# A change to a kernel

A Trainium2 kernel in raw Bass. Each change is traced through the code before it is run; then its result is given, and at the end why.

## The inputs

From the reference program:

~~~python
kernel_name = 'mk_decoder_postln_d1_seqx_r8_e7f242'
~~~

The reference program's inputs, by name, type and shape:

~~~text
x: float32 [32, 128, 128]
ctx_1024: float32 [32, 77, 128]
L0_attn_Wq: float32 [128, 128]
L0_attn_bq: float32 [128]
L0_attn_Wk: float32 [128, 128]
L0_attn_bk: float32 [128]
L0_attn_Wv: float32 [128, 128]
L0_attn_bv: float32 [128]
L0_attn_Wo: float32 [128, 128]
L0_attn_bo: float32 [128]
L0_xattn_W_Q: float32 [16, 128, 64]
L0_xattn_W_K: float32 [16, 128, 64]
L0_xattn_W_V: float32 [16, 128, 64]
L0_xattn_W_O: float32 [1024, 128]
L0_ffn_Wr: float32 [128, 8]
L0_ffn_W1: float32 [8, 128, 512]
L0_ffn_b1: float32 [8, 512]
L0_ffn_W2: float32 [8, 512, 128]
L0_ffn_b2: float32 [8, 128]
~~~

## The kernel

This version passes the check below. Parts that the changes do not touch are left out, as marked.

~~~python
from collections import namedtuple
from contextlib import ExitStack
import concourse.bass as bass
from concourse import mybir
ALU = mybir.AluOpType
ACT = mybir.ActivationFunctionType
AX = mybir.AxisListType
F32 = mybir.dt.float32
# ... lines 9 to 14 stand in the diff
KEYS = 77
HEADS = 16
DK = 64
HK = HEADS * KEYS
CH = -(-HK // P)
HKP = CH * P
E = 8
F = 512
FC = F // P
EPS = 1e-5
SELF_SCALE = -1.0 / 8.0
CROSS_SCALE = 1.0 / 8.0
ROW = P + E
RING_BANKS = 4
PHASES = 4
KEYS_MAIN = 64
KEYS_REST = KEYS - KEYS_MAIN
REST = 8 * KEYS_REST
GROUPS = [(0, 4), (4, 8), (8, CH)]
def early_heads(phase):
    return range(0, 8) if phase % 2 == 0 else range(8, 16)
def units_of(phase):
    units = [(("P2T", 1, g), "post") for g in range(3)]
    units += [("QK", "prep"), ("V", "prep"), (("AV2", 1), "post")]
    if phase == 0:
        units += [(("rest first", u), "first pair") for u in range(4)] + [(("VO first", u), "first pair") for u in range(4)]
    units += [(("VO", u), "values") for u in range(2)]
    if phase == 3:
        units += [(("A", h), "A first") for h in range(8)]
    heads = [(("A", h), "A even" if phase % 2 == 0 else "A odd") for h in early_heads(phase)]
    units += heads[0:3] + [(("P2T", 0, g), "cross") for g in range(3)] + [("x2T", "post")]
    units += heads[3:6] + [(("AV2", 0), "cross")]
    if phase in (1, 2):
        units += [(("rest", u), "rest 1" if phase == 1 else "rest 2") for u in range(2 * phase - 2, 2 * phase)]
    units += heads[6:8] + [(("VO", u), "values") for u in range(2, 4)] + [("LG", "post")]
    while len(units) % RING_BANKS:
        units.append((("none", len(units)), None))
    return units
def runs(stage, q):
    if stage == "prep":
        return -1 <= q < PAIRS - 1
    if stage == "cross":
        return 0 <= q < PAIRS
    if stage == "post":
        return 1 <= q <= PAIRS
    if stage == "ahead":
        return q % 2 == 0 and -2 <= q < PAIRS - 2
    if stage == "main keys":
        return -2 <= q < PAIRS - 2
    if stage == "A first":
        return q == -1
    if stage == "A even":
        return q % 2 == 0 and 0 <= q < PAIRS - 2
    if stage == "A odd":
        return q % 2 == 1 and -1 <= q < PAIRS - 2
    if stage == "values":
        return 0 <= q < PAIRS - 1
    if stage == "first pair":
        return q == 0
    if stage == "rest 1":
        return q % PHASES == 1 and 1 <= q < PAIRS - 4
    if stage == "rest 2":
        return q % PHASES == 2 and 2 <= q < PAIRS - 4
    return False
UNITS = [units_of(phase) for phase in range(PHASES)]
SLOT = [{name: k for k, (name, _) in enumerate(units)} for units in UNITS]
A_SLOT = (0, 1, 0, 2)
At = namedtuple("At", "p first nth turn")
TOKENS = B * P
TOPK = max(4, -(-2 * TOKENS // E))
SB = TOPK // P
NONE = float(TOKENS)
VALUES_BY_DVE = (1,)
FIRST_HEADS_BY_DVE = (1, 3, 5, 7)
# ... lines 89 to 94 stand in the diff
    return 2 * (ROUNDS - 1 - r) - NBIT
LEFTS = sum(answer_shift(r) > 0 for r in range(ROUNDS))
def shifted_four(r):
    k = answer_shift(r)
    v = FOUR << k & 0xFFFFFFFF if k >= 0 else FOUR >> -k
    return v - (1 << 32) if v >> 31 else v
def clip(n, most):
    return max(0, min(n, most)) if isinstance(n, int) else n
def bank_of(at, name):
    return SLOT[at.first % PHASES][name] % RING_BANKS
def step_before(at):
    return At(at.p - 1, at.first - 1, None, at.turn)
def fills_before(at, name):
    bank = bank_of(at, name)
    phase = at.first % PHASES
    total = sum(runs(stage, q) for q in range(-2, at.first) for k, (_, stage) in enumerate(UNITS[q % PHASES])
                if k % RING_BANKS == bank)
    total += sum(runs(stage, at.first) for k, (_, stage) in enumerate(UNITS[phase][:SLOT[phase][name]])
                 if k % RING_BANKS == bank)
    if at.turn is not None:
        each = sum(runs(stage, q) for q in range(1, 1 + PHASES) for k, (_, stage) in enumerate(UNITS[q % PHASES])
                   if k % RING_BANKS == bank)
        total = each * at.turn + total
    return total
def by_act(c):
    return 2 if c == B // 4 - 1 else 4 - (c % 2 == 0)
def wait(eng, sem, count):
    if isinstance(count, int) and count <= 0:
        return
    eng.wait_ge(sem, count)
def wait_apart(eng, sem, count, passed):
    wait(eng, sem, count)
    if not isinstance(count, int):
        eng.sem_inc(passed, 1)
def attention_steps(eng, step):
    def at(p, first, nth, turn=None):
        step(At(p, first, nth, turn))
    for p in range(-2, 1):
        at(p, p, (p + 1) // 2)
    with eng.Fori(0, (PAIRS - 4) // PHASES) as i:
        for k in range(1, 1 + PHASES):
            at(PHASES * i + k, k, 2 * i + (k + 1) // 2, i)
    for p in range(PAIRS - 3, PAIRS + 1):
        at(p, p, (p + 1) // 2)
def decoder_layer(nc, x, ctx_1024, ctx_rest, WqWkWo, Wv, bqkv, bo, W_Q, W_K, W_V, W_O, Wr, W1, b1, W2, b2, out):
    ctx = ExitStack()
    with ctx:
        def sb(name, shape, dt=F32):
            return ctx.enter_context(nc.sbuf_tensor(name, shape, dt))
        def sem(name):
            return ctx.enter_context(nc.semaphore(name))
        PS = ctx.enter_context(nc.psum_tensor("PS", [P, 8, 512], F32))
        ring = [PS[:, 3 + k, :] for k in range(RING_BANKS)]
        small = PS[:, 7, :]
        ident = sb("ident", [P, P])
        ones = sb("ones", [P, P])
        mhalf = sb("mhalf", [P, 2])
        wv = sb("wv", [P, P])
        brow = sb("brow", [1, P + E * P])
        bcol = sb("bcol", [P, 3])
        bq = sb("bq", [P, 1])
        shared1 = sb("shared1", [P, 3 * SB * ROW])
        xg = shared1[:, :].rearrange("p (b s n) -> p b s n", b=3, s=SB)
        won = sb("won", [P, HEADS // 2, P])
        wT = sb("wT", [P, 3, P])
        wvo = sb("wvo", [P, 2, P])
        wheadsT = sb("wheadsT", [P, 3, HEADS // 2, P])
        with ExitStack() as attention:
            def part(name, shape, dt=F32):
                return attention.enter_context(nc.sbuf_tensor(name, shape, dt))
            halves = [part(f"heads_{k}", [P, 2 * HEADS, P], F32R) for k in ("hi", "lo")]
            cT = [part(f"cT_{k}", [P, 4 * KEYS], F32R) for k in ("hi", "lo")]
            cmain = [part(f"cmain_{k}", [P, 2, 2 * KEYS_MAIN], F32R) for k in ("hi", "lo")]
            VOeven = part("VOeven", [P, 2 * HKP])
        MT = [t[:, 0:HEADS, :] for t in halves]
        NN = [t[:, HEADS:2 * HEADS, :] for t in halves]
        fin = sb("fin", [P, B, P])
        w1 = sb("w1", [P, E, F])
        w2 = sb("w2", [P, E, FC, P])
        wr = sb("wr", [P, E])
        b1T = sb("b1T", [P, E * FC])
        b2b = sb("b2b", [P, E, P])
        xboth = [sb(f"xboth{k}", [P, 2, 2, P]) for k in range(2)]
        xin = [t[:, 0, :, :] for t in xboth]
        xT = [t[:, 1, :, :] for t in xboth]
        cin = sb("cin", [P, 4 * KEYS])
        crin = sb("crin", [P, REST])
        crest = [sb(f"crest_{k}", [P, REST], F32R) for k in ("hi", "lo")]
        stage = sb("stage", [REST, 2, 4 * P])
        xbo = sb("xbo", [P, 2, P])
        qT = sb("qT", [P, 2, P])
        kT = sb("kT", [P, 2, P])
        vs = sb("vs", [P, 2, P])
        smin = sb("smin", [P, 2])
        pself = sb("pself", [P, 2, P])
        ssum = sb("ssum", [P, 2])
        srcp = sb("srcp", [P, 2])
        pselfT = sb("pselfT", [P, 2, P])
        st1 = sb("st1", [P, 2, 6])
        mv1 = sb("mv1", [P, 2, 2])
        ve1 = sb("ve1", [P, 2])
        rs1 = sb("rs1", [P, 2])
        x1 = [sb(f"x1_{k}", [P, 2, P]) for k in range(2)]
        x1T = sb("x1T", [P, 2, P])
        shared3 = sb("shared3", [P, FC * TOPK + TOKENS])
        A = shared3[:, 0:6 * HK].rearrange("p (b n) -> p b n", b=6)
        hid = shared3[:, 0:FC * TOPK].rearrange("p (c t) -> p c t", c=FC)
        landed = shared3[:, FC * TOPK:FC * TOPK + TOKENS].rearrange("p (b d) -> p b d", b=B)
        VO = [t.rearrange("p (e c d) -> p e c d", e=2, c=CH)
              for t in (VOeven[:, :], shared1[:, 0:2 * HKP])]
        pc = sb("pc", [P, 2, HK])
        onehot = pc[:, :, :].rearrange("p e n -> p (e n)")[:, 0:B * P // 2].bitcast(BF16).rearrange(
            "p (b s) -> p b s", b=B)
        pn = sb("pn", [P, 2, HKP])
        ye = pn[:, :, :].rearrange("p e n -> p (e n)")[:, 0:2 * TOPK].rearrange("p (b s d) -> p b s d", b=2, s=SB)
        pT = sb("pT", [P, 2, HKP])
        xeT = pT[:, 0, 0:TOPK]
        first_rest = pT[0:REST, 1, 0:8 * P].rearrange("p (u n) -> p u n", u=2)
        cmax = sb("cmax", [P, 2, HEADS])
        csum = sb("csum", [P, 2, HEADS])
        crcp = sb("crcp", [P, 2, HEADS])
        r2 = sb("r2", [P, 2, P])
        st2 = sb("st2", [P, 2, 6])
        mv2 = sb("mv2", [P, 2, 2])
        ve2 = sb("ve2", [P, 2])
        rs2 = sb("rs2", [P, 2])
        x2 = [sb(f"x2_{k}", [P, 2, P]) for k in range(2)]
        x2T = sb("x2T", [P, 2, P])
        logits = sb("logits", [P, B, E])
        gates = sb("gates", [P, B, E])
        gmax = sb("gmax", [P, B])
# ... lines 226 to 231 stand in the diff
        groupi = sb("groupi", [P, P], I32)
        passed = sb("passed", [P, 3 + 4])
        npassed = sb("npassed", [P, 1])
        nextpat = sb("nextpat", [P, 4], I32)
        three = sb("three", [P, 4], I32)
        shifts = sb("shifts", [P, ROUNDS], I32)
        pattern = sb("pattern", [P, ROUNDS + 1, 4], I32)
        cand = sb("cand", [P, 2, 4], I32)
        thr8 = sb("thr8", [E, E])
        thrb = sb("thrb", [P, E])
        before = sb("before", [P, P], BF16)
        beforef = sb("beforef", [P, P])
        onesb = sb("onesb", [P, P], BF16)
        keep = sb("keep", [P, E, 2 * B])
        taken = sb("taken", [P, E, 2, B], BF16)
        totals = sb("totals", [P, 2 * E * B])
        slot = sb("slot", [P, E, 2, B])
        slot2 = sb("slot2", [P, E, 2, B])
        sloti = sb("sloti", [P, E, B], I32)
        slotlo = sb("slotlo", [P, E, B], I32)
        slothi = sb("slothi", [P, E, B], I32)
        iota = sb("iota", [P, P], I32)
        iotab = sb("iotab", [P, B], I32)
        iotap = sb("iotap", [P, 1], I32)
        pcol = sb("pcol", [P, 1])
        hot8 = sb("hot8", [P, B, SB], BF16)
        tokens = sb("tokens", [P, B, SB, 2], BF16)
        idx = sb("idx", [P, E, SB], I32)
        zeros = sb("zeros", [P, 2 * P])
        stf = sb("stf", [P, B, 6])
        mvf = sb("mvf", [P, B, 2])
        vef = sb("vef", [P, B])
        rsf = sb("rsf", [P, B])
        nmf = sb("nmf", [P, B])
        self_in = sem("self_in")
        heads_in = [sem(f"heads_in{k}") for k in range(3)]
        wo_in = sem("wo_in")
        wv_in = sem("wv_in")
        small_in = sem("small_in")
        route_in = sem("route_in")
        x_in = [sem(f"x_in{k}") for k in range(2)]
        c_in = sem("c_in")
        consts = sem("consts")
        setup_full = sem("setup_full")
        setup_dve = sem("setup_dve")
        setup_act = sem("setup_act")
        full = [sem(f"ring_full{k}") for k in range(RING_BANKS)]
        free = [sem(f"ring_free{k}") for k in range(RING_BANKS)]
        ct_hi = sem("ct_hi")
        ct_lo = sem("ct_lo")
        cmain_done = sem("cmain_done")
        passed_pool = sem("passed_pool")
        cr_in = sem("cr_in")
        cr_hi = sem("cr_hi")
        cr_lo = sem("cr_lo")
        rest_out = sem("rest_out")
        rest_in = [sem(f"rest_in{k}") for k in range(2)]
        self_full = sem("self_full")
        self_free = sem("self_free")
        s2_full = sem("s2_full")
        s2_free = sem("s2_free")
        cmax_done = sem("cmax_done")
        cexp_done = sem("cexp_done")
        csum_done = sem("csum_done")
        crcp_done = sem("crcp_done")
        pn_done = sem("pn_done")
        smin_done = sem("smin_done")
        bq_done = sem("bq_done")
        sexp_done = sem("sexp_done")
        srcp_done = sem("srcp_done")
        xbo_done = sem("xbo_done")
        ln1_steps = sem("ln1_steps")
        ln2_steps = sem("ln2_steps")
        r2_done = sem("r2_done")
        var1 = sem("var1")
        rstd1 = sem("rstd1")
        var2 = sem("var2")
        rstd2 = sem("rstd2")
        x1_done = sem("x1_done")
        x2_done = sem("x2_done")
        stored = [sem(f"stored{k}") for k in range(2)]
        passed_dve = sem("passed_dve")
        passed_sp = sem("passed_sp")
        chain = sem("chain")
        attended = sem("attended")
        w1_in = sem("w1_in")
        w2_in = sem("w2_in")
        g_sub = sem("g_sub")
        g_exp = sem("g_exp")
        gates_done = sem("gates_done")
        late_full = sem("late_full")
        group_done = sem("group_done")
# ... lines 324 to 329 stand in the diff
        thrb_full = sem("thrb_full")
        taken_done = sem("taken_done")
        prefix_full = sem("prefix_full")
        onehot_done = sem("onehot_done")
        tokens_done = sem("tokens_done")
        list_full = sem("list_full")
        idx_done = sem("idx_done")
        gathered = [[sem(f"gathered{b}_{h}") for h in range(SB)] for b in range(3)]
        xeT_full = sem("xeT_full")
        xeT_done = sem("xeT_done")
        hid_full = sem("hid_full")
        hid_done = sem("hid_done")
        ye_full = sem("ye_full")
        ye_added = sem("ye_added")
        ye_done = sem("ye_done")
        cleared = sem("cleared")
        scattered = [sem(f"scattered{k}") for k in range(2)]
        fin_x = sem("fin_x")
        landed_in = [sem(f"landed_in{c}") for c in range(B // 4)]
        landed_added = sem("landed_added")
        last_by_pool = sem("last_by_pool")
        fin_var = sem("fin_var")
        fin_rstd = sem("fin_rstd")
        fin_shifted = sem("fin_shifted")
        fin_done = sem("fin_done")
        fin_pool = sem("fin_pool")
        fin_dve = sem("fin_dve")
        out_done = sem("out_done")
        table = nc.dram_tensor("table", [TOKENS, ROW], F32, kind="Internal").ap()
        spread = [nc.dram_tensor(f"spread{e}", [TOKENS, P], F32, kind="Internal").ap() for e in range(E)]
        rest = nc.dram_tensor("rest", [PAIRS // PHASES, 2 * PHASES, HEADS, KEYS_REST, P], F32, kind="Internal").ap()
        rest_pairs = rest.rearrange("r (q e) (c h) k d -> (r q) (h k) e c d", e=2, c=2)
        to_clear = [t.rearrange("(q p e) d -> q p (e d)", q=PAIRS, p=P) for t in spread]
        def ring_wait_free(eng, at, name):
            wait(eng, free[bank_of(at, name)], fills_before(at, name))
        def ring_wait_full(eng, at, name):
            wait(eng, full[bank_of(at, name)], fills_before(at, name) + 1)
        def ring_wait_copied(eng, at, name):
            wait(eng, free[bank_of(at, name)], fills_before(at, name) + 1)
        HID_BANKS = (5, 6)
        CONSTS = 21
        SETUP = [("M", g) for g in range(4)] + [("fold", 0)] + [("N", g) for g in range(4)]
        SETUP_BANK = [0, 1, 2, 0, 1, 2, 0, 1, 2]
        FOLD = SETUP.index(("fold", 0))
        N_FIRST = FOLD + 1
        def setup_wait_copied(eng, k):
            if k in DVE_UNITS:
                eng.wait_ge(setup_dve, DVE_UNITS.index(k) + 1)
            else:
                eng.wait_ge(setup_act, ACT_UNITS.index(k) + 1)
        def setup_copy(k, copy):
            kind, g = SETUP[k]
            src = PS[:, SETUP_BANK[k], :]
            if kind == "fold":
                copy(wvo[:, :, :].rearrange("p a b -> p (a b)"), src[:, 0:2 * P], 1.0)
            else:
                hi, lo = [t.rearrange("p (b i a) d -> p b a i d", a=2, i=4)[:, g // 2, g % 2, :, :]
                          for t in (MT if kind == "M" else NN)]
                copy((hi, lo), src.rearrange("p (i d) -> p i d", d=P), CROSS_SCALE if kind == "M" else 1.0)
        ACT_UNITS = list(range(len(SETUP)))
        DVE_UNITS = [k for k, (kind, _) in enumerate(SETUP) if kind in "MN"]
        def values_pair(at):
            return (at.first + 1) % 2
        def heads_by_dve(at, h):
            return at.first == -1 and h % 8 in FIRST_HEADS_BY_DVE
        def head_copy(at, h, copy):
            name = ("A", h)
            odd = A_SLOT[(at.first // 2 * 2 + 3) % PHASES]
            if at.first % 2:
                odd = A_SLOT[(at.first + 2) % PHASES]
            src = ring[bank_of(at, name)][:, 0:4 * KEYS].rearrange("p (q e k) -> p q e k", q=2, e=2)
            dst = A.rearrange("p (s e) n -> p s e n", e=2)[:, 0:3:odd, :, h * KEYS:(h + 1) * KEYS]
            if odd == 1:
                dst = A.rearrange("p (s e) n -> p s e n", e=2)[:, 0:2, :, h * KEYS:(h + 1) * KEYS]
            copy(name, dst, src)
        def halves_of(at, name, copy):
            kind, u = name
# ... lines 407 to 521 left out
        def y_bank(e, h, s):
            if e == E - 1:
                return PS[:, (1, 2, 3, 4)[s], h * P:(h + 1) * P]
            return PS[:, 1 + h, s * P:(s + 1) * P]
# ... lines 526 to 648 left out
        def _(act):
# ... lines 650 to 654 left out
            def set_up(dst, src, scale):
                if isinstance(dst, tuple):
                    dst = dst[0]
                act.activation(dst, src, ACT.Copy, scale=scale).then_inc(setup_act, 1)
# ... lines 659 to 663 left out
            def copy(at, name, dst, src):
                ring_wait_full(act, at, name)
                act.activation(dst, src, ACT.Copy).then_inc(free[bank_of(at, name)], 1)
            def step(at):
# ... lines 668 to 682 left out
                def copy_half(name, src, dst, last):
                    if not last:
                        ring_wait_full(act, at, name)
                    i = act.activation(dst, src, ACT.Copy)
# ... lines 687 to 695 left out
                def x1_transposed():
                    wait(act, self_full, 4 * (p + 1) + 4)
                    act.activation(x1T[:, :, :].rearrange("p e t -> p (e t)"), small[:, 0:2 * P],
                                   ACT.Copy).then_inc(self_free, 1)
# ... lines 700 to 705 left out
                def self_pT():
                    wait(act, self_full, 4 * (p + 1) + 2)
                    act.activation(pselfT[:, :, :].rearrange("p e t -> p (e t)"), small[:, 0:2 * P],
                                   ACT.Copy).then_inc(self_free, 1)
# ... lines 710 to 721 left out
                def rest_keys(n):
                    wait(act, cr_in, 16 * n)
                    act.activation(crest[0][:, :], crin[:, :], ACT.Copy).then_inc(cr_hi, 1)
                if first == -1:
                    queries_copy()
                    set_up_units(0, N_FIRST)
                    self_exp()
                    own_values_copy()
                    heads_copy(range(0, 4))
                    self_pT()
                    heads_copy(range(4, 8))
                    set_up_units(N_FIRST, N_FIRST + 3)
                    heads_copy(range(8, 12))
                    set_up_units(N_FIRST + 3, len(SETUP))
                    rest_keys(1)
                    heads_copy(range(12, 16))
                    x1_transposed()
                    return
                prep, cross, post = runs("prep", first), runs("cross", first), runs("post", first)
                values = runs("values", first)
                heads = runs("A even", first) or runs("A odd", first)
                if post:
                    cross_pT(1)
                if prep:
                    queries_copy()
                    own_values_copy()
                if first == 0:
                    rest_copy(("rest first", 0))
                if cross:
                    cross_exp(0)
                if first == 0:
                    rest_copy(("rest first", 2))
                if runs("ahead", first):
                    wait(act, c_in, 16 * (nth + 2))
                    act.activation(cT[0][:, :], cin[:, :], ACT.Copy).then_inc(ct_hi, 1)
                if runs("rest 1", first):
                    rest_keys(turn + 2)
                if first == 0:
                    self_exp()
                    for u in range(3):
                        halves_of(at, ("VO first", u), copy_half)
                if values:
                    values_copy(0)
                    values_copy(1)
                if prep and first:
                    self_exp()
                if heads:
                    heads_copy(mine[0:3])
                if prep and cross:
                    self_pT()
                if cross:
                    cross_pT(0)
                if post:
                    copy(at, "x2T", x2T[:, :, :].rearrange("p e t -> p (e t)"), bank("x2T")[:, 0:2 * P])
                if cross:
                    cross_exp(1)
                if heads:
                    heads_copy(mine[3:6])
                for u in range(4):
                    if runs("rest 1" if u < 2 else "rest 2", first):
                        if u % 2 == 0:
                            wait(act, rest_out, 16 * 4 * PHASES * (turn + 1) + 16 * PHASES * u)
                        rest_copy(("rest", u))
                if heads:
                    heads_copy(mine[6:8])
                if prep:
                    x1_transposed()
                if values:
                    values_copy(2)
                    values_copy(3)
                if post:
                    logits_copy()
                if first == 0:
                    act.wait_ge(rest_out, 16 * 4 * PHASES)
                if first == PAIRS - 1:
                    act.wait_ge(g_sub, 1)
                    act.activation(gates[:, 0:B - 4, :], gates[:, 0:B - 4, :], ACT.Exp).then_inc(g_exp, 1)
            act.wait_ge(small_in, 16 * 2)
            act.activation(bq[:, :], bcol[:, 0:1], ACT.Copy, scale=SELF_SCALE).then_inc(bq_done, 1)
# ... lines 801 to 806 stand in the diff
            def copy_rows(e, h):
                act.wait_ge(xeT_full, 2 * e + h + 1)
                act.activation(xeT[:, 512 * h:512 * h + 512], PS[:, 3 + h, :], ACT.Copy).then_inc(xeT_done, 1)
            for e in range(E):
                copy_rows(e, 0)
                if 0 < e < E - 1:
                    copy_rows(e, 1)
                for n in range(2 * FC):
                    h, c = divmod(n, FC)
                    if e in (0, E - 1) and n == FC:
                        copy_rows(e, 1)
                    act.wait_ge(hid_full, 2 * FC * e + n + 1)
                    act.activation(hid[:, c, 512 * h:512 * h + 512], PS[:, HID_BANKS[(2 * FC * e + n) % len(HID_BANKS)], :], ACT.Gelu,
                                   bias=b1T[:, FC * e + c:FC * e + c + 1]).then_inc(hid_done, 1)
            for c in range(B // 4):
                act.wait_ge(fin_shifted, c + 1)
                for b in range(4 * c, 4 * c + by_act(c)):
                    act.activation(fin[:, b, :], fin[:, b, :], ACT.Identity, bias=nmf[:, b:b + 1],
                                   scale=rsf[:, b:b + 1]).then_inc(fin_done, 1)
        @block.vector
        def _(dve):
            dve.wait_ge(consts, 9)
            for r in range(ROUNDS + 1):
                shift = max(2 * (ROUNDS - 1 - r), 0)
                if r == 0:
                    i = dve.tensor_scalar(pattern[:, r, :], three[:, :], shift, None, ALU.logical_shift_left)
                elif r < ROUNDS:
                    i = dve.tensor_scalar(pattern[:, r, :], three[:, :], shift, shifted_four(r - 1),
                                          ALU.logical_shift_left, ALU.bitwise_xor)
                else:
                    i = dve.tensor_scalar(pattern[:, r, :], three[:, :], 0, shifted_four(r - 1),
                                          ALU.bitwise_and, ALU.bitwise_xor)
            i.then_inc(chain, 1)
            dve.wait_ge(consts, 13)
            dve.tensor_scalar(groupi[:, :], groupi[:, :], E - 1, None, ALU.bitwise_and).then_inc(chain, 1)
            dve.wait_ge(chain, 2)
            dve.tensor_scalar(group[:, :], groupi[:, :], 0.0, None, ALU.is_equal).then_inc(group_done, 1)
            def set_up(dst, src, scale):
                if isinstance(dst, tuple):
                    dve.scalar_tensor_tensor(out=dst[1], in0=src, scalar=scale, in1=dst[0].bitcast(F32),
                                             op0=ALU.mult, op1=ALU.subtract).then_inc(setup_dve, 1)
                else:
                    dve.tensor_copy(dst, src).then_inc(setup_dve, 1)
            def set_up_units(first, last):
                for k in DVE_UNITS:
                    if first <= k < last:
                        dve.wait_ge(setup_full, k + 1)
                        if k in DVE_UNITS:
                            dve.wait_ge(setup_act, ACT_UNITS.index(k) + 1)
                        setup_copy(k, set_up)
            links = [2]
            def link(i):
                links[0] += 1
                i.then_inc(chain, 1)
                dve.wait_ge(chain, links[0])
            def gates_shifted(a, z):
                link(dve.tensor_reduce(gmax[:, a:z], logits[:, a:z, :], AX.X, ALU.max))
                dve.tensor_tensor(gates[:, a:z, :], logits[:, a:z, :], gmax[:, a:z].unsqueeze(2).to_broadcast([P, z - a, E]),
                                  ALU.subtract).then_inc(g_sub, 1)
            def gates_divided(a, z):
                dve.wait_ge(g_exp, 1 if a == 0 else 2)
                link(dve.tensor_reduce(gsum[:, a:z], gates[:, a:z, :], AX.X, ALU.add))
                link(dve.reciprocal(grcp[:, a:z], gsum[:, a:z]))
                dve.tensor_tensor(gates[:, a:z, :], gates[:, a:z, :], grcp[:, a:z].unsqueeze(2).to_broadcast([P, z - a, E]),
                                  ALU.mult).then_inc(gates_done, 1)
            def step(at):
                p, first, nth, turn = at
                parity, phase = first % 2, first % PHASES
                def second_norm(q, e, par, earlier):
                    wait(dve, rstd2, 2 * q + e + 1)
                    wait(dve, stored[par], 16 * earlier)
                    dve.tensor_scalar(x2[par][:, e, :], r2[:, e, :], mv2[:, e, 0:1], rs2[:, e:e + 1],
                                      ALU.subtract, ALU.mult).then_inc(x2_done, 1)
                def cross_max(e):
                    wait(dve, s2_full, 2 * p + e + 1)
                    s = PS[:, 0:3, :].rearrange("p a b -> p (a b)")[:, 0:HK].rearrange("p (h k) -> p h k", h=HEADS)
                    dve.tensor_reduce(cmax[:, e, :], s, AX.X, ALU.max).then_inc(cmax_done, 1)
                def cross_sub(e):
                    wait(dve, cmax_done, 2 * p + e + 1)
                    s = PS[:, 0:3, :].rearrange("p a b -> p (a b)")[:, 0:HK].rearrange("p (h k) -> p h k", h=HEADS)
# ... lines 887 to 939 left out
                    i = dve.tensor_copy(dst, src)
                    if last:
                        i.then_inc(free[bank_of(at, name)], 1)
                def self_min():
                    wait(dve, self_full, 4 * (p + 1) + 1)
                    dve.tensor_reduce(smin[:, :], small[:, 0:2 * P].rearrange("p (e k) -> p e k", e=2), AX.X,
                                      ALU.min).then_inc(smin_done, 1)
                def first_normed():
                    wait(dve, rstd1, p + 2)
                    for e in range(2):
                        dve.tensor_scalar(x1[1 - parity][:, e, :], small[:, e * P:(e + 1) * P], mv1[:, e, 0:1], rs1[:, e:e + 1],
                                          ALU.subtract, ALU.mult).then_inc(x1_done, 1)
                def rest_keys(n):
                    wait(dve, cr_hi, n)
                    dve.tensor_tensor(crest[1][:, :], crin[:, :], crest[0][:, :].bitcast(F32),
                                      ALU.subtract).then_inc(cr_lo, 1)
                if first == -1:
                    set_up_units(0, N_FIRST)
                    self_min()
                    heads_copy(range(0, 8))
                    first_norm()
                    set_up_units(N_FIRST, N_FIRST + 1)
                    first_normed()
                    set_up_units(N_FIRST + 1, N_FIRST + 3)
                    heads_copy(range(8, 12))
                    set_up_units(N_FIRST + 3, len(SETUP))
                    rest_keys(1)
                    heads_copy(range(12, 16))
                    return
                prep, cross, post = runs("prep", first), runs("cross", first), runs("post", first)
                if cross:
                    cross_max(0)
                    cross_sub(0)
                if first == 0:
                    for u in (1, 3):
                        name = ("rest first", u)
                        copy(name, rest_half(name), ring[bank_of(at, name)][0:REST, :])
                if cross:
                    cross_sum(0)
                if runs("ahead", first):
                    wait(dve, ct_hi, nth + 2)
                    dve.tensor_tensor(cT[1][:, :], cin[:, :], cT[0][:, :].bitcast(F32),
                                      ALU.subtract).then_inc(ct_lo, 1)
                if runs("rest 1", first):
                    rest_keys(turn + 2)
                if prep:
                    self_min()
                if post:
                    second_stats(p - 1, 1, 1 - parity)
                if runs("values", first):
                    for u in VALUES_BY_DVE if first else ():
                        halves_of(at, ("VO", u), copy_half)
                if cross:
                    cross_max(1)
                if post:
                    second_norm(p - 1, 1, 1 - parity, nth - 1)
                if first == PAIRS:
                    gates_divided(0, B - 4)
                if cross:
                    cross_sub(1)
                if first == 0:
                    halves_of(at, ("VO first", 3), copy_half)
                    halves_of(at, ("VO", 1), copy_half)
                if prep:
                    first_norm()
                if cross:
                    cross_sum(1)
                if first == PAIRS - 1:
                    ring_wait_copied(dve, At(PAIRS - 2, PAIRS - 2, None, None), "LG")
                    gates_shifted(0, B - 4)
                if prep:
                    first_normed()
                if cross:
                    second_stats(p, 0, parity)
                    second_norm(p, 0, parity, nth - parity)
            attention_steps(dve, step)
# ... lines 1016 to 1033 stand in the diff
                                       accum_out=npassed[:, :]))
                link(dve.scalar_tensor_tensor(
                    out=cand[:, (r + 1) % 2, :], in0=npassed[:, :].bitcast(I32).to_broadcast([P, 4]),
                    scalar=shifts[:, r:r + 1], in1=nextpat[:, :],
                    op0=ALU.logical_shift_left if r < LEFTS else ALU.logical_shift_right, op1=ALU.bitwise_xor))
            dve.tensor_scalar(thr8[:, :], ident[0:E, 0:E], cand[0:E, ROUNDS % 2, 3:4].bitcast(F32), None,
                              ALU.mult).then_inc(thr8_done, 1)
            dve.wait_ge(thrb_full, 1)
            link(dve.tensor_copy(thrb[:, :], PS[:, 1, 8:8 + E]))
            g = gates[:, :, :].rearrange("p b e -> p e b")
            t = thrb[:, :].unsqueeze(2).to_broadcast([P, E, B])
            def take(a, z):
                dve.tensor_tensor(taken[:, a:z, 0, :], g[:, a:z, :], t[:, a:z, :], ALU.is_gt)
                dve.tensor_tensor(taken[:, a:z, 1, :], g[:, a:z, :], t[:, a:z, :], ALU.is_equal).then_inc(taken_done, 1)
            def slots(a, z):
                dve.wait_ge(prefix_full, 1 if a == 0 else 2)
                earlier, whole = [PS[:, 4, 2 * B * k:2 * B * (k + 1)] if a == 0 else PS[:, 2 + k, 2 * B * a:2 * B * z]
                                  for k in range(2)]
                flat = "p e a b -> p (e a b)"
                part = slice(2 * B * a, 2 * B * z)
                link(dve.tensor_tensor_scan(totals[:, part], keep[:, :, :].rearrange("p n b -> p (n b)")[:, part],
                                            whole, 0.0, ALU.mult, ALU.add))
                link(dve.tensor_tensor(slot2[:, a:z, :, :].rearrange(flat), earlier, totals[:, part], ALU.add))
                link(dve.scalar_tensor_tensor(out=slot[:, a:z, :, :].rearrange(flat),
                                              in0=slot2[:, a:z, :, :].rearrange(flat), scalar=-NONE,
                                              in1=taken[:, a:z, :, :].rearrange(flat), op0=ALU.add, op1=ALU.mult))
                link(dve.scalar_tensor_tensor(out=sloti[:, a:z, :], in0=slot[:, a:z, 0, :], scalar=NONE,
                                              in1=slot[:, a:z, 1, :], op0=ALU.add, op1=ALU.add))
                dve.tensor_scalar(slotlo[:, a:z, :], sloti[:, a:z, :], P - 1, None, ALU.bitwise_and)
                link(dve.tensor_scalar(slothi[:, a:z, :], sloti[:, a:z, :], 7, None, ALU.logical_shift_right))
            def one_hots(e):
                if e:
                    dve.wait_ge(list_full, e)
                link(dve.tensor_tensor(hot8[:, :, :], slothi[:, e, :].unsqueeze(2).to_broadcast([P, B, SB]),
                                       iota[:, 0:SB].unsqueeze(1).to_broadcast([P, B, SB]), ALU.is_equal))
                dve.tensor_tensor(tokens[:, :, :, 0], hot8[:, :, :],
                                  iotab[:, :].unsqueeze(2).to_broadcast([P, B, SB]), ALU.mult)
                dve.tensor_scalar(tokens[:, :, :, 1], hot8[:, :, :], pcol[:, 0:1], None, ALU.mult).then_inc(tokens_done, 1)
                for q in range(4):
                    b = B // 4 * q
                    dve.tensor_tensor(onehot[:, b:b + B // 4, :], columns.unsqueeze(1).to_broadcast([P, B // 4, P]),
                                      slotlo[:, e, b:b + B // 4].unsqueeze(2).to_broadcast([P, B // 4, P]),
                                      ALU.is_equal).then_inc(onehot_done, 1)
            def make_idx(e):
                dve.wait_ge(list_full, e + 1)
                with nc.allow_low_precision(reason="numbers of tokens are whole and below 2 ** 24"):
                    dve.tensor_reduce(idx[:, e, :], PS[:, 7, 0:2 * SB].rearrange("p (s a) -> p s a", a=2), AX.X,
                                      ALU.add).then_inc(idx_done, 1)
            def last_results():
                e = E - 1
                dve.wait_ge(scattered[e % 2], 16 * SB * (e // 2))
                for n in range(SB):
                    dve.wait_ge(ye_full, blocks_through(e, n))
                    y = y_bank(e, n // 4, n % 4)
                    dve.tensor_tensor(y, y, b2b[:, e, :], ALU.add).then_inc(ye_added, 1)
                    dve.wait_ge(ye_added, blocks_through(e, n))
                    dve.wait_ge(gathered[e % 3][n], 16 * (e // 3 + 1))
                    dve.tensor_scalar(ye[:, e % 2, n, :], y, xg[:, e % 3, n, P + e:P + e + 1], None,
                                      ALU.mult).then_inc(ye_done, 1)
            def results(e, h):
                if e >= 2:
                    dve.wait_ge(scattered[e % 2], 16 * SB * (e // 2))
                dve.wait_ge(ye_full, 2 * e + h + 1)
                y = PS[:, 1 + h, :].rearrange("p (s d) -> p s d", d=P)
                dve.tensor_tensor(y, y, b2b[:, e:e + 1, :].to_broadcast([P, 4, P]), ALU.add).then_inc(ye_added, 1)
                dve.wait_ge(ye_added, 2 * e + h + 1)
                for s in range(4 * h, 4 * h + 4):
                    dve.wait_ge(gathered[e % 3][s], 16 * (e // 3 + 1))
                dve.tensor_tensor(ye[:, e % 2, 4 * h:4 * h + 4, :], y,
                                  xg[:, e % 3, 4 * h:4 * h + 4, P + e:P + e + 1].to_broadcast([P, 4, P]),
                                  ALU.mult).then_inc(ye_done, 1)
            def add_landed(e, first, last):
                if e == 0 and first == 0:
                    dve.wait_ge(fin_x, 16)
                for c in range(first, last):
                    dve.wait_ge(landed_in[c], 16 * (e + 1))
                    if e:
# ... lines 1111 to 1142 left out
            for c in range(B // 4):
                if c in LAST_BY_POOL:
                    dve.wait_ge(last_by_pool, LAST_BY_POOL.index(c) + 1)
                else:
                    dve.wait_ge(landed_in[c], 16 * E)
                    link(dve.tensor_tensor(fin[:, 4 * c:4 * c + 4, :], fin[:, 4 * c:4 * c + 4, :],
# ... lines 1149 to 1151 left out
                link(i)
                for b in range(4 * c, 4 * c + 4):
                    i = dve.bn_aggr(mvf[:, b, :], stf[:, b, :])
                link(i)
# ... lines 1156 to 1165 left out
        def _(pe):
            pe.wait_ge(consts, 2)
            def keep_warm(n, bank=7):
                for _ in range(n):
                    pe.matmul(PS[:, bank, 0:P], ones[:, :], ones[:, :], start=True, stop=True)
            keep_warm(WARM)
            pe.wait_ge(consts, 4)
            def set_up_unit(k):
# ... lines 1174 to 1178 left out
                bank = PS[:, SETUP_BANK[k], :]
# ... lines 1180 to 1198 left out
            def step(at):
# ... lines 1200 to 1227 left out
                def cross_scores(e):
                    wait(pe, s2_free, 2 * p + e)
                    for n in range(3):
                        a, b = n * 512, min((n + 1) * 512, HK)
                        i = pe.matmul(PS[:, n, 0:b - a], x1T[:, e, :], A[:, 2 * A_SLOT[phase] + e, a:b], start=True, stop=True)
# ... lines 1233 to 1401 left out
            for g in range(2):
                i = pe.transpose(PS[:, 0, g * P:(g + 1) * P],
                                 gates[:, B // 2 * g:B // 2 * (g + 1), :].rearrange("p b e -> p (b e)"), ident[:, :])
            i.then_inc(gatesT_full, 1)
            pe.wait_ge(group_done, 1)
            for r in range(ROUNDS):
                pe.wait_ge(counted, r + 1)
                pe.matmul(PS[:, 1, 0:7], group[:, :], count[:, r % 2, :], start=True, stop=True).then_inc(summed, 1)
                if r < 2:
                    pe.matmul(PS[:, 5 + r, :], ones[0:1, :], brow[0:1, P + 512 * r:P + 512 * (r + 1)],
                              start=True, stop=True).then_inc(late_full, 1)
            pe.wait_ge(thr8_done, 1)
            pe.matmul(PS[:, 1, 8:8 + E], ones[0:E, :], thr8[:, :], start=True, stop=True).then_inc(thrb_full, 1)
            def prefix(a, z):
                pe.wait_ge(taken_done, 1 if a == 0 else 2)
                t = taken[:, a:z, :, :].rearrange("p e a b -> p (e a b)")
                earlier, whole = [PS[:, 4, 2 * B * k:2 * B * (k + 1)] if a == 0 else PS[:, 2 + k, 2 * B * a:2 * B * z]
# ... lines 1419 to 1422 left out
            def make_list(e):
# ... lines 1424 to 1426 left out
                for b in range(B):
                    if b % (B // 4) == 0:
                        pe.wait_ge(onehot_done, 4 * e + b // (B // 4) + 1)
                    i = pe.matmul(PS[:, 7, 0:2 * SB], onehot[:, b, :], tokens[:, b, :, :].rearrange("p s a -> p (s a)"),
                                  start=(b == 0), stop=(b == B - 1))
                i.then_inc(list_full, 1)
            def transpose_rows(e, h):
                if e:
                    pe.wait_ge(xeT_done, 2 * (e - 1) + h + 1)
                for s in range(4):
                    pe.wait_ge(gathered[e % 3][4 * h + s], 16 * (e // 3 + 1))
                    i = pe.transpose(PS[:, 3 + h, s * P:(s + 1) * P], xg[:, e % 3, 4 * h + s, 0:P], ident[:, :])
                i.then_inc(xeT_full, 1)
            def hidden(e, h):
                pe.wait_ge(xeT_done, 2 * e + h + 1)
                for c in range(FC):
# ... lines 1443 to 1445 left out
                    pe.matmul(PS[:, HID_BANKS[k % len(HID_BANKS)], :], w1[:, e, c * P:(c + 1) * P], xeT[:, 512 * h:512 * h + 512],
# ... lines 1447 to 1534 left out
~~~

## The check

Each version is built for the chip and then run in the instruction-level simulator with its race detector on. The run must end, and the outputs must be finite and agree with the reference within bounds. A version can fail by a data race, a semaphore race, a deadlock, NaN or inf, wrong values, a read of memory that it has not written, or a refusal by the build. The simulator fills memory that was never written with NaN and refuses most reads of bytes that still belong to an earlier tile.

## Change 1, to the kernel above

~~~diff
--- before.py
+++ after.py
@@ -9,6 +9,7 @@
 F32R = mybir.dt.float32r
 BF16 = mybir.dt.bfloat16
 I32 = mybir.dt.int32
+U16 = mybir.dt.uint16
 P = 128
 B = 32
 PAIRS = B // 2
@@ -89,6 +90,7 @@
 LAST_BY_POOL = (1, 3, 5)
 WARM = 12
 ROUNDS = 15
+UPPER_ROUNDS = 7
 FOUR = 0x40800000
 NBIT = 21
 def answer_shift(r):
@@ -226,6 +228,7 @@
         gsum = sb("gsum", [P, B])
         grcp = sb("grcp", [P, B])
         gatesT = sb("gatesT", [P, 2 * P])
+        gatesT_upper = sb("gatesT_upper", [P, 2 * P], BF16)
         above = sb("above", [P, 3, 2 * P], BF16)
         count = sb("count", [P, 2, 3 + 4], BF16)
         group = sb("group", [P, P], BF16)
@@ -324,6 +327,7 @@
         late_done = sem("late_done")
         gates_stored = sem("gates_stored")
         gatesT_full = sem("gatesT_full")
+        gatesT_copied = sem("gatesT_copied")
         counted = sem("counted")
         summed = sem("summed")
         thr8_done = sem("thr8_done")
@@ -801,6 +805,10 @@
             attention_steps(act, step)
             act.wait_ge(g_sub, 2)
             act.activation(gates[:, B - 4:B, :], gates[:, B - 4:B, :], ACT.Exp).then_inc(g_exp, 1)
+            act.wait_ge(gatesT_full, 1)
+            act.activation(gatesT_upper[:, :].bitcast(U16), PS[:, 0, 0:2 * P].bitcast(U16)[:, 1::2],
+                           ACT.Copy).then_inc(gatesT_copied, 1)
+            act.activation(gatesT[:, :], PS[:, 0, 0:2 * P], ACT.Copy).then_inc(gatesT_copied, 1)
             act.wait_ge(late_full, 2)
             act.activation(b2b[:, :, :].rearrange("p (a b) d -> p a (b d)", a=2), PS[:, 5:7, :],
                            ACT.Copy).then_inc(late_done, 1)
@@ -1016,18 +1024,19 @@
             ring_wait_copied(dve, At(PAIRS, PAIRS, PAIRS // 2, None), "LG")
             gates_shifted(B - 4, B)
             gates_divided(B - 4, B)
-            dve.wait_ge(gatesT_full, 1)
-            link(dve.tensor_copy(gatesT[:, :], PS[:, 0, 0:2 * P]))
+            dve.wait_ge(gatesT_copied, 1)
             columns = PS[:, 0, 2 * P:3 * P].bitcast(I32)
             for r in range(ROUNDS):
                 now = pattern[:, 0, :] if r == 0 else cand[:, r % 2, :]
+                gates_now = gatesT_upper if r < UPPER_ROUNDS else gatesT
                 for j in range(3):
-                    i = dve.tensor_scalar(above[:, j, :], gatesT[:, :], now[:, j:j + 1].bitcast(F32), None,
+                    i = dve.tensor_scalar(above[:, j, :], gates_now[:, :], now[:, j:j + 1].bitcast(F32), None,
                                           ALU.is_ge, ALU.add, accum_out=count[:, r % 2, j:j + 1])
                 i.then_inc(counted, 1)
                 dve.tensor_tensor(nextpat[:, :], pattern[:, r + 1, :], now[:, 3:4].to_broadcast([P, 4]),
                                   ALU.bitwise_xor)
                 if r == 0:
+                    dve.wait_ge(gatesT_copied, 2)
                     link(dve.tensor_copy(columns, iota[:, :]))
                 dve.wait_ge(summed, r + 1)
                 link(dve.tensor_scalar(passed[:, :], PS[:, 1, 0:7], float(TOPK), None, ALU.is_ge, ALU.add,
~~~

### Trace

1. The diff, hunk by hunk.
 - `U16` dtype alias.
 - `UPPER_ROUNDS = 7`, against `ROUNDS = 15`.
 - `gatesT_upper`, [128, 256] BF16, 512 bytes per partition.
 - One semaphore, `gatesT_copied`.
 - ACT, after its last `Exp`: a wait on `gatesT_full`, a strided U16 copy out of PSUM bank 0 into `gatesT_upper`, a full copy into `gatesT`, each incrementing `gatesT_copied`.
 - DVE: the wait on `gatesT_full` and the linked copy into `gatesT` go; a wait on `gatesT_copied` 1 comes in; rounds 0 to 6 read `gatesT_upper`; in round 0 a wait for 2 precedes the write of `columns` (bank 0, columns 256 to 383).

2. Space and names. 512 bytes are new. The printed allocations: about 38168 bytes up to `wheadsT`, then 49152 for `fin`, `w1`, `w2` (the attention stack's 47520 is released and overlaid), and the remainder brings the total near 203700, plus 512. The Trainium skill gives about 208 KiB usable, 212992 bytes, so the margin exceeds 8 KiB. The semaphore lists printed stay below the 256 on the core, of which some are reserved.

3. The U16 copy's shapes. `PS[:, 0, 0:2 * P].bitcast(U16)` turns 256 fp32 into 512 half-words; `[:, 1::2]` picks 1, 3, ..., 511, 256 elements. The destination, 256 BF16 viewed as U16, also has 256. Half-word 1 of a little-endian fp32 is the upper one: sign, exponent and 7 mantissa bits, the truncated bf16 pattern.

4. Is that read legal? The source starts at byte 2 of bank 0, a multiple of the element size. The Trainium skill states on the PSUM page that ScalarE reads PSUM at any dtype at a multiple of its element size, and that a 2-byte-aligned read returned right values. The narrow-write warning concerns outputs in PSUM; this output is in SBUF. `Copy` goes through fp32: a whole number of at most 65535 survives both conversions exactly. Bits are kept.

5. Who writes the source? PE does two transposes into `PS[:, 0, g * P:(g + 1) * P]`, then `i.then_inc(gatesT_full, 1)` on the last. Both 128-column pieces are fp32 and fill columns 0 to 255. MATMULs complete in program order, so the count of 1 covers both. ACT reads after `act.wait_ge(gatesT_full, 1)`.

6. Does a truncated gate give the same comparison? For nonnegative g and a threshold t whose low 16 bits are zero, g >= t exactly when the upper half of g is >= t. So the candidates of rounds 0 to 6 must have zero low halves. `shift = max(2 * (ROUNDS - 1 - r), 0)`: r=0 gives 28, r=3 gives 22, r=6 gives 16, r=7 gives 14. The new two-bit digits of round 6 sit at bits 16 and 17.

7. The prefix part. `npassed` is a float; `passed` has 7 columns and `FOUR` = 0x40800000 is XORed out, so the four constant columns give 4.0 and the count 0 to 3 appears at bits 21 and 22. `answer_shift(r)` = 2*(14-r) - 21: r=0 gives +7, digits to bits 28 and 29; r=5 gives -3, to 18 and 19; r=6 gives -5, to 16 and 17. The float's other set bits are those of `FOUR`, and `pattern[:, r + 1, :]` carries `shifted_four(r)`, which cancels them. Hence in round 6 every candidate has bits only at 16 and above. Round 7, with bits 14 and 15, takes `gatesT`. Seven is the exact limit, and it is respected.

8. Negative values or an overflow? Softmax gates lie in 0 to 1. Candidates in round 0 use bits 28 and 29, positive floats. DVE converts bf16 to fp32 exactly and `is_ge` compares there. Counts over 256 elements go into `count` in BF16 as they did; 256 is exact in bf16.

9. First read of `gatesT_upper`. DVE executes `dve.wait_ge(gatesT_copied, 1)`; only ACT increments it, first on the upper copy. The Trainium skill says ACT is a strict FIFO, and the two increments come from one engine in that order. A count of 1 can only mean the upper copy is done. No second meaning, so no semaphore race.

10. First read of `gatesT`. Round 7 is its first reader. In round 0, `dve.wait_ge(gatesT_copied, 2)` already ran on the same queue, so rounds 7 to 14 are ordered after the full copy.

11. Bank 0 conflicts. Could DVE write `columns` while ACT still reads bank 0? The wait for 2 stands immediately before `link(dve.tensor_copy(columns, iota[:, :]))`. What DVE does earlier in round 0, the three `tensor_scalar`s and `nextpat`, is in SBUF. PE in the meantime writes bank 1 (`PS[:, 1, 0:7]`) and banks 5 and 6. Closed.

12. The removed link. It took away one `chain` increment and its wait; `links[0]` is counted as the code is emitted, so later DVE waits shift together. No printed line on another engine waits on `chain`; the Pool body is left out. The wait also ordered the old `gatesT` write before its reader, now done by `gatesT_copied`. `nextpat` is still followed by a completed link before `cand` reads it.

13. Deadlock? ACT increments `g_exp` before the new wait. DVE then runs `gates_divided(B - 4, B)`, PE transposes, ACT copies twice, DVE starts round 0. ACT next waits for `late_full` 2, which needs PE's rounds 0 and 1, which need `counted` from DVE, which needs from ACT nothing past the two copies ACT has already issued. No cycle.

14. Neighbours on ACT: `b2b` is read from banks 5 and 6 and shares nothing with the new outputs. `gatesT_upper` is its own tensor, written once, so no write-after-read arises.

15. Weighing. The riskiest new access is the odd half-word read of bank 0 with the reduced-precision comparison; the shift table in steps 6 and 7 closes its value, and the wait for 2 closes its bank overlap. What remains is whether the builder takes a U16 activation on a stepped PSUM view; nothing printed argues against it. The forecast is that the version passes.

Verdict before the run: it passes the check (chance of passing: 89 in 100).

### Result

The version passed the check. It also gave the right result on a Trainium2 chip.

## Why change 1 passed

A near version failed with a data race:

~~~text
PsumBankConflict: PSUM bank conflict (core 0): Activation READ(PS) and the earlier DVE READ(PS) both use PSUM bank 0, partitions 0-31, and nothing orders them: the earlier instruction is DVE instruction #555 and engine Activation is only synchronized with DVE instructions through #554.
Prior Instruction I-3070 : DVE TensorCopy wait:S[gatesT_full]>=1 out=[dt.uint16@gatesT_upper_set:[[256, 128], [1, 256]]] in=[dt.uint16@PS_set+1:[[8192, 128], [2, 256]]]  update:S[chain]++1
[cut]
~~~

From that version to this one:

~~~diff
--- before.py
+++ after.py
@@ -807,4 +807,6 @@
             act.activation(gates[:, B - 4:B, :], gates[:, B - 4:B, :], ACT.Exp).then_inc(g_exp, 1)
             act.wait_ge(gatesT_full, 1)
+            act.activation(gatesT_upper[:, :].bitcast(U16), PS[:, 0, 0:2 * P].bitcast(U16)[:, 1::2],
+                           ACT.Copy).then_inc(gatesT_copied, 1)
             act.activation(gatesT[:, :], PS[:, 0, 0:2 * P], ACT.Copy).then_inc(gatesT_copied, 1)
             act.wait_ge(late_full, 2)
@@ -1023,6 +1025,5 @@
             gates_shifted(B - 4, B)
             gates_divided(B - 4, B)
-            dve.wait_ge(gatesT_full, 1)
-            link(dve.tensor_copy(gatesT_upper[:, :].bitcast(U16), PS[:, 0, 0:2 * P].bitcast(U16)[:, 1::2]))
+            dve.wait_ge(gatesT_copied, 1)
             columns = PS[:, 0, 2 * P:3 * P].bitcast(I32)
             for r in range(ROUNDS):
@@ -1036,5 +1037,5 @@
                                   ALU.bitwise_xor)
                 if r == 0:
-                    dve.wait_ge(gatesT_copied, 1)
+                    dve.wait_ge(gatesT_copied, 2)
                     link(dve.tensor_copy(columns, iota[:, :]))
                 dve.wait_ge(summed, r + 1)
~~~

Rule (skill page on PSUM, and the message): two engines may not touch one PSUM bank in the same quadrant unordered, read against read included.

The easiest place to break this is PSUM bank 0, where the transposed gates lie. In the near version both engines waited only for `gatesT_full`: DVE then copied the upper halves into `gatesT_upper`, while ACT copied `gatesT` from the same columns. The message names that pair: `Activation READ(PS) and the earlier DVE READ(PS)`, with DVE instruction #555 (I-3070, update `chain`) ordered by nothing against ACT.

Here ACT makes both copies on its own strict FIFO queue. DVE's copy out of bank 0 is gone; `dve.wait_ge(gatesT_copied, 1)` orders only its SBUF read of `gatesT_upper`. DVE's next access to bank 0 is the write of `columns`, and `dve.wait_ge(gatesT_copied, 2)` holds it until ACT's second read has completed. In between, the printed DVE lines touch SBUF only.

The values hold because candidates through round 6 have zero low halves: the pattern shift is 2 * (15 - 1 - 6) = 16. Comparing truncated nonnegative gates therefore gives the same answer, and round 7, with shift 14, uses `gatesT`.

The trace in hindsight. The forecast was right. Step 11 decided it: `columns` waits for the count of 2, after both ACT reads of bank 0. Steps 6 and 7 settle the values: shifts 16 and 14 for rounds 6 and 7 recount correctly, as does `answer_shift(6)` = -5. The space sum recounts to 203680 bytes before the new 512. The doubt left in step 15, a U16 activation on a stepped PSUM view, is settled by the build, the simulator and the chip run. Step 12 notes the left-out Pool body, and steps 5 and 13 rest on PE lines partly left out.

To carry over. When a PSUM evacuation is split into two copies that touch one bank in the same quadrant, check that both run on one engine or are ordered, for example by a semaphore, since two engines only reading there unordered already conflict. Where a low-precision copy feeds a bitwise search, check that every candidate compared with it has zero bits in the dropped half.
